# A change to a kernel

A Trainium2 kernel in raw Bass. Each change is traced through the code before it is run; then its result is given, and at the end why.

## The inputs

The reference program's inputs, by name, type and shape:

~~~text
x: float32 [2, 2048, 640]
ctx_2048: float32 [2, 77, 1024]
fside_Bx4x4_0: float32 [2, 4, 4]
L0_xattn_w_q: float32 [640, 640]
L0_xattn_w_k: float32 [1024, 640]
L0_xattn_w_v: float32 [1024, 640]
L0_xattn_w_k_ip: float32 [1024, 640]
L0_xattn_w_v_ip: float32 [1024, 640]
L0_xattn_w_out: float32 [640, 640]
L0_xattn_b_out: float32 [640]
~~~

## The kernel

This version passes the check below.

~~~python
from contextlib import ExitStack
import concourse.bass as bass
from concourse import mybir
F32 = mybir.dt.float32
F32R = mybir.dt.float32r
ALU = mybir.AluOpType
ACT = mybir.ActivationFunctionType
AX_X = mybir.AxisListType.X
P = 128
BATCH, SEQ, D, C = 2, 2048, 640, 1024
HEADS, DH = 20, 32
DUMMY, IP = 4, 4
TOKENS = 77
TEXT = TOKENS - DUMMY - IP
IMG = DUMMY + IP
IMG_PAD = 32
CTX_COLS = 2 * TEXT + IMG_PAD
BOXES = 4
GRID_W, GRID_H = 64, 32
NEG = -10000.0
SCALE = float(DH) ** -0.5
KD = D // P
KC = C // P
SQ = 32
KEYS = 96
KB = KEYS // SQ
QB = P // SQ
HG = P // DH
GW = HG * TOKENS
W = 512
QT = W // P
TILES = SEQ // W
UNITS = BATCH * TILES * KD
AHEAD_Q, AHEAD_S = 2, 1
LATE = KD
K_SLOTS, V_SLOTS, AHEAD_K = 2, 3, 2
V_SLOT, V_ROUND = (0, 1, 2, 0, 2), (0, 0, 0, 1, 1)
V_OLD = {3: 0, 4: 2}
V_OLD_STEP = {2: 3, 3: 4}
X_JOBS = {0: (0, 1, 2), 1: (3, 4)}
FIRST_X_STEPS = (1, 2)
WO_JOBS = {4: (0,), 5: (1,), 6: (2,), 7: (3,), 8: (4,)}
BEHIND_OUT = KD + 1
def xattn_kernel(nc, x, ctx, bbox, grid, eye, w_q, w_k, w_v, w_k_ip, w_v_ip, w_out, b_out, out):
    es = ExitStack()
    at = {}
    LINE, ROW = 64, W * 4
    top = [-(-nc.sbuf_base // ROW) * ROW]
    def sb(name, shape, dt=F32):
        at[name] = top[0]
        n = 4
        for s in shape[1:]:
            n *= s
        top[0] += -(-n // LINE) * LINE
        assert top[0] <= nc.sbuf_usable_end, (name, top[0], nc.sbuf_usable_end)
        return nc.alloc_sbuf_tensor_at(name, shape, dt, offset=at[name])
    def over(name, owner, shape, offset=0):
        return nc.alloc_sbuf_tensor_at(name, shape, F32, offset=at[owner] + offset)
    def sem(name):
        return es.enter_context(nc.semaphore(name))
    with es:
        x_hi = sb("x_hi", [P, BATCH, KD, W], F32R)
        x_lo = sb("x_lo", [P, BATCH, KD, W], F32R)
        o_hi = sb("o_hi", [P, BATCH, KD, W], F32R)
        o_lo = sb("o_lo", [P, BATCH, KD, W], F32R)
        prob_k = sb("prob_k", [P, 2, QB, QT * HG, SQ])
        prob = sb("prob", [P, 2, QT * HG, KEYS])
        prob_t = sb("prob_t", [P, 2, KB, QT * HG, SQ])
        q = sb("q", [P, 2, W])
        assert top[0] % ROW == 0
        wq_hi = sb("wq_hi", [P, KD, D], F32R)
        wq_lo = sb("wq_lo", [P, KD, D], F32R)
        wo_hi = sb("wo_hi", [P, KD, D], F32R)
        wo_lo = sb("wo_lo", [P, KD, D], F32R)
        stage = sb("stage", [P, KD, D])
        v = sb("v", [P, BATCH, D])
        k = sb("k", [P, BATCH, KD, TOKENS])
        eye_sb = sb("eye_sb", [P, P + BATCH * IMG])
        ident = eye_sb[:, 0:P]
        fold = eye_sb[:, P:P + BATCH * IMG].rearrange("p (b n) -> p b n", b=BATCH)
        vt = sb("vt", [P, BATCH, TOKENS])
        mask = sb("mask", [P, BATCH, TILES, QT, IMG])
        bias = sb("bias", [P, KD])
        box = sb("box", [P, BATCH, BOXES, 4])
        grid_sb = sb("grid_sb", [P, 1 + TILES * QT])
        text_max = sb("text_max", [P, 2, QT, HG])
        img_max = sb("img_max", [P, 2, QT, HG])
        den = sb("den", [P, 2, 2, QT * HG])
        rden = sb("rden", [P, 2, 2, QT * HG])
        scratch = sb("scratch", [P, BATCH * TILES * QT * (2 * BOXES + 1) + 2 * BATCH * BOXES])
        img_part = sb("img_part", [P, 2, P])
        res = sb("res", [P, 2, W])
        half = KD * W * 4
        x0_raw = over("x0_raw", "o_lo", [P, KD, W])
        wk_raw = over("wk_raw", "o_hi", [P, K_SLOTS, KC, P], half)
        wki_raw = over("wki_raw", "o_lo", [P, K_SLOTS, KC, P], half)
        wv_raw = over("wv_raw", "wo_hi", [P, V_SLOTS, KC, P])
        wvi_raw = over("wvi_raw", "wo_lo", [P, V_SLOTS, KC, P])
        ctx_sb = over("ctx_sb", "res", [P, KC, CTX_COLS])
        assert at["res"] + KC * CTX_COLS * 4 <= nc.sbuf_usable_end
        ps = es.enter_context(nc.psum_tensor("ps", [P, 8, 512], F32))
        Q_BANK, OUT_BANK, O_BANK = 4, 5, 7
        LAST_BANKS = [6, 0, 1, 2, 3]
        WARM_BANK, WARM = 3, 11
        V_BANK, PART_COL = 6, 256
        K_BANKS = [5, 6, 5, 5, 5]
        K_PART_BANKS = [6, 6, 5, 5, 5]
        k_places = [ps[:, bank, 0:BATCH * TOKENS].rearrange("p (b n) -> p b n", b=BATCH) for bank in K_BANKS]
        v_place = ps[:, V_BANK, 0:BATCH * TOKENS].rearrange("p (b n) -> p b n", b=BATCH)
        v_turned = ps[0:TOKENS, V_BANK, 0:BATCH * P].rearrange("p (b n) -> p b n", b=BATCH)
        stage_loaded = [sem(f"stage_loaded{k}") for k in range(KD)]
        stage_hi = sem("stage_hi")
        stage_lo = sem("stage_lo")
        x0_loaded = [sem(f"x0_loaded{k}") for k in range(KD)]
        x0_hi = sem("x0_hi")
        x0_lo = sem("x0_lo")
        grid_loaded = sem("grid_loaded")
        eye_loaded = sem("eye_loaded")
        bias_loaded = sem("bias_loaded")
        ctx_loaded = sem("ctx_loaded")
        wk_loaded = [sem(f"wk_loaded{s}") for s in range(K_SLOTS)]
        wk0_loaded = [sem(f"wk0_loaded{h}") for h in range(2)]
        wki_loaded = [sem(f"wki_loaded{s}") for s in range(K_SLOTS)]
        wv_loaded = [sem(f"wv_loaded{s}") for s in range(V_SLOTS)]
        wvi_loaded = [sem(f"wvi_loaded{s}") for s in range(V_SLOTS)]
        k_part_made = sem("k_part_made")
        k_part_copied = sem("k_part_copied")
        v_part_made = sem("v_part_made")
        v_part_copied = sem("v_part_copied")
        zeros_set = sem("zeros_set")
        mask_step = sem("mask_step")
        kt_made = sem("kt_made")
        k_copied = sem("k_copied")
        vt_made = sem("vt_made")
        vt_copied = sem("vt_copied")
        v_made = sem("v_made")
        v_copied = sem("v_copied")
        q_made = sem("q_made")
        q_copied = sem("q_copied")
        scores_made = sem("scores_made")
        scores_used = sem("scores_used")
        text_max_done = sem("text_max_done")
        img_max_done = sem("img_max_done")
        shifted = sem("shifted")
        exp_done = sem("exp_done")
        sums_done = sem("sums_done")
        rden_done = sem("rden_done")
        prob_done = sem("prob_done")
        turned = sem("turned")
        moved = [sem(f"moved{k}") for k in range(2)]
        o_made = sem("o_made")
        o_hi_done = sem("o_hi_done")
        o_lo_done = sem("o_lo_done")
        out_made = sem("out_made")
        res_loaded = [sem(f"res_loaded{k}") for k in range(2)]
        late_loaded = [sem(f"late_loaded{k}") for k in range(LATE)]
        finished = sem("finished")
        stored = [sem(f"stored{k}") for k in range(2)]
        def place(c):
            return (c // KD) % BATCH, c // (BATCH * KD), c % KD
        def turns(prologue, step, epilogue):
            prologue()
            for c in range(UNITS):
                step(c)
            epilogue()
        def exists(c):
            return 0 <= c < UNITS
        def is_early(c):
            return c < KD
        def is_late(c):
            return c >= UNITS - LATE
        def moves(c):
            return 16 * QB * KB * (c // 2 + 1)
        def q_bank(c):
            return O_BANK if c == 1 else Q_BANK
        def out_bank(c):
            return Q_BANK if c == UNITS - BEHIND_OUT - 1 else OUT_BANK
        def out_tile(c):
            if is_late(c):
                k = c - (UNITS - LATE)
                return stage[:, k, 0:W], late_loaded[k], 16
            return res[:, c % 2, :], res_loaded[c % 2], 16 * (c // 2 + 1)
        def step_jobs(c):
            if c in WO_JOBS:
                jobs = [("w_out", g) for g in WO_JOBS[c]]
            else:
                jobs = []
            first = c - c % KD + KD
            return [("x", first + k) for k in X_JOBS.get(c % KD, ()) if exists(first + k)] + jobs
        JOBS = [("w_q", g) for g in range(KD)] + [j for c in range(UNITS) for j in step_jobs(c)]
        NUMBER = {job: n for n, job in enumerate(JOBS)}
        block = es.enter_context(nc.Block())
        @block.sync
        def _(sp):
            def load(job):
                what, n = job
                src, width = {"w_q": (w_q, D), "w_out": (w_out, D), "x": (x, W)}[what]
                number = NUMBER[job]
                if number >= KD:
                    sp.wait_ge(stage_lo, number - KD + 1)
                sp.dma_start(stage[:, number % KD, 0:width], src[n]).then_inc(stage_loaded[number % KD], 16)
            def load_k(g, dst, src, loaded):
                if g >= K_SLOTS:
                    sp.wait_ge(kt_made, g - K_SLOTS + 1)
                sp.dma_start(dst[:, g % K_SLOTS, :, :], src[g]).then_inc(loaded[g % K_SLOTS], 16)
            def load_v(g, dst, src, loaded):
                if g in V_OLD:
                    sp.wait_ge(vt_made, V_OLD[g] + 1)
                sp.dma_start(dst[:, V_SLOT[g], :, :], src[g]).then_inc(loaded[V_SLOT[g]], 16)
            def move(c, kb):
                sp.wait_ge(turned, c + 1)
                if c >= 2:
                    sp.wait_ge(o_made, c - 1)
                for a in range(QB):
                    sp.dma_start(prob_k[SQ * kb:SQ * kb + SQ, c % 2, a, :, :],
                                 prob_t[SQ * a:SQ * a + SQ, c % 2, kb, :, :]).then_inc(moved[c % 2], 16)
            def residual(c):
                tile, loaded, _ = out_tile(c)
                if c < 2:
                    sp.wait_ge(vt_made, KD)
                elif is_late(c):
                    sp.wait_ge(stage_lo, len(JOBS))
                else:
                    sp.wait_ge(stored[c % 2], 16 * (c // 2))
                sp.dma_start(tile, x[c]).then_inc(loaded, 16)
            def store(c):
                sp.wait_ge(finished, c + 1)
                sp.dma_start(out[c], out_tile(c)[0]).then_inc(stored[c % 2], 16)
            def prologue():
                load(("w_q", 0))
                for kt in range(KD):
                    sp.dma_start(x0_raw[:, kt, :], x[kt]).then_inc(x0_loaded[kt], 16)
                load(("w_q", 1))
                sp.dma_start(ctx_sb[:, :, :], ctx).then_inc(ctx_loaded, 16)
                load_k(0, wki_raw, w_k_ip, wki_loaded)
                for half in range(2):
                    kts = slice(KC // 2 * half, KC // 2 * half + KC // 2)
                    sp.dma_start(wk_raw[:, 0, kts, :], w_k[0].rearrange("p (k n) -> p k n", n=P)[:, kts, :]).then_inc(wk0_loaded[half], 16)
                sp.dma_start(grid_sb[:, :], grid).then_inc(grid_loaded, 16)
                sp.dma_start(box[:, :, :, :], bbox).then_inc(grid_loaded, 16)
                sp.dma_start(eye_sb[:, :], eye).then_inc(eye_loaded, 16)
                load_k(1, wk_raw, w_k, wk_loaded)
                load_k(1, wki_raw, w_k_ip, wki_loaded)
                load(("w_q", 2))
                load_v(0, wv_raw, w_v, wv_loaded)
                load_k(2, wk_raw, w_k, wk_loaded)
                load_k(2, wki_raw, w_k_ip, wki_loaded)
                load(("w_q", 3))
                load_v(0, wvi_raw, w_v_ip, wvi_loaded)
                load(("w_q", 4))
                load_k(3, wk_raw, w_k, wk_loaded)
                load_k(3, wki_raw, w_k_ip, wki_loaded)
                load_k(4, wk_raw, w_k, wk_loaded)
                load_k(4, wki_raw, w_k_ip, wki_loaded)
                load_v(1, wv_raw, w_v, wv_loaded)
                load_v(1, wvi_raw, w_v_ip, wvi_loaded)
            def step(c):
                if exists(c - BEHIND_OUT - 1):
                    store(c - BEHIND_OUT - 1)
                for job in step_jobs(c):
                    load(job)
                if c == 1:
                    load_v(2, wv_raw, w_v, wv_loaded)
                    load_v(2, wvi_raw, w_v_ip, wvi_loaded)
                    sp.dma_start(bias[:, :], b_out).then_inc(bias_loaded, 16)
                if c in V_OLD_STEP:
                    load_v(V_OLD_STEP[c], wv_raw, w_v, wv_loaded)
                    load_v(V_OLD_STEP[c], wvi_raw, w_v_ip, wvi_loaded)
                if exists(c - BEHIND_OUT + 1):
                    residual(c - BEHIND_OUT + 1)
                for kb in range(2):
                    move(c, kb)
            def epilogue():
                for c in range(UNITS - LATE, UNITS):
                    residual(c)
                for c in range(UNITS - BEHIND_OUT - 1, UNITS):
                    store(c)
                    if c + 2 < UNITS - LATE:
                        residual(c + 2)
                for k in range(2):
                    sp.wait_ge(stored[k], 16 * (UNITS // 2))
            turns(prologue, step, epilogue)
        @block.gpsimd
        def _(pool):
            def low(job):
                what, n = job
                slot = stage[:, NUMBER[job] % KD, :]
                pool.wait_ge(stage_hi, NUMBER[job] + 1)
                if what == "x":
                    b, _, kt = place(n)
                    nc.gpsimd.tensor_tensor(x_lo[:, b, kt, :], slot[:, 0:W], x_hi[:, b, kt, :].bitcast(F32),
                                            ALU.subtract).then_inc(stage_lo, 1)
                else:
                    hi, lo = {"w_q": (wq_hi, wq_lo), "w_out": (wo_hi, wo_lo)}[what]
                    nc.gpsimd.tensor_tensor(lo[:, n, :], slot, hi[:, n, :].bitcast(F32), ALU.subtract).then_inc(stage_lo, 1)
            def prologue():
                pool.wait_ge(stage_lo, 2)
                low(("w_q", 2))
            def step(c):
                par = c % 2
                pool.wait_ge(rden_done, c + 1)
                e = prob[:, par, :, :]
                nc.gpsimd.tensor_tensor(e[:, :, 0:TEXT], e[:, :, 0:TEXT],
                                        rden[:, par, 0, :].unsqueeze(2).to_broadcast([P, QT * HG, TEXT]), ALU.mult)
                nc.gpsimd.tensor_tensor(e[:, :, TEXT:TOKENS], e[:, :, TEXT:TOKENS],
                                        rden[:, par, 1, :].unsqueeze(2).to_broadcast([P, QT * HG, IMG]),
                                        ALU.mult).then_inc(prob_done, 1)
                if c < 2:
                    low(("w_q", 3 + c))
                if c - 1 in FIRST_X_STEPS:
                    for job in step_jobs(c - 2):
                        low(job)
                elif c > max(FIRST_X_STEPS):
                    for job in step_jobs(c - 1):
                        low(job)
            turns(prologue, step, lambda: None)
        @block.scalar
        def _(act):
            def high(job):
                what, n = job
                number = NUMBER[job]
                slot = stage[:, number % KD, :]
                act.wait_ge(stage_loaded[number % KD], 16 * (number // KD + 1))
                if what == "x":
                    b, _, kt = place(n)
                    if n >= 2 * KD:
                        act.wait_ge(q_made, (n // KD - 1) * KD)
                    nc.scalar.activation(x_hi[:, b, kt, :], slot[:, 0:W], ACT.Copy).then_inc(stage_hi, 1)
                else:
                    hi = {"w_q": wq_hi, "w_out": wo_hi}[what]
                    nc.scalar.activation(hi[:, n, :], slot, ACT.Copy).then_inc(stage_hi, 1)
            def copy_q(c):
                act.wait_ge(q_made, c + 1)
                if c >= 2:
                    act.wait_ge(scores_made, c - 1)
                nc.scalar.activation(q[:, c % 2, :], ps[:, q_bank(c), :], ACT.Copy, scale=SCALE).then_inc(q_copied, 1)
            def exp(c):
                act.wait_ge(shifted, c + 1)
                nc.scalar.activation(prob[:, c % 2, :, 0:TOKENS], prob[:, c % 2, :, 0:TOKENS], ACT.Exp).then_inc(exp_done, 1)
            def move_rest(c):
                act.wait_ge(turned, c + 1)
                if c >= 2:
                    act.wait_ge(o_made, c - 1)
                for a in range(QB):
                    act.dma_start(prob_k[2 * SQ:2 * SQ + SQ // 2, c % 2, a, :, :],
                                  prob_t[SQ * a:SQ * a + SQ // 2, c % 2, 2, :, :]).then_inc(moved[c % 2], 16)
            def copy_k_part(g):
                act.wait_ge(k_part_made, g + 1)
                nc.scalar.activation(img_part[:, 0, :], ps[:, K_PART_BANKS[g], PART_COL:PART_COL + P], ACT.Copy).then_inc(k_part_copied, 1)
            def copy_v_part(g):
                act.wait_ge(v_part_made, g + 1)
                nc.scalar.activation(img_part[:, 1, :], ps[:, V_BANK, PART_COL:PART_COL + P], ACT.Copy).then_inc(v_part_copied, 1)
            def copy_k(g):
                act.wait_ge(kt_made, g + 1)
                nc.scalar.activation(k[:, :, g, :], k_places[g], ACT.Copy).then_inc(k_copied, 1)
            def copy_vt(g):
                act.wait_ge(vt_made, g + 1)
                if g > 0:
                    act.wait_ge(v_made, g)
                nc.scalar.activation(vt[:, :, :], v_place, ACT.Copy).then_inc(vt_copied, 1)
            def copy_v(g):
                act.wait_ge(v_made, g + 1)
                nc.scalar.activation(v[0:TOKENS, :, P * g:P * g + P], v_turned, ACT.Copy).then_inc(v_copied, 1)
            def o_high(c):
                b, t, g = place(c)
                act.wait_ge(o_made, c + 1)
                if c >= 2 * KD:
                    act.wait_ge(out_made, (c // KD - 1) * KD)
                nc.scalar.activation(o_hi[:, b, g, :], ps[:, O_BANK, :], ACT.Copy).then_inc(o_hi_done, 1)
            def prologue():
                high(("w_q", 0))
                for kt in range(KD):
                    act.wait_ge(x0_loaded[kt], 16)
                    nc.scalar.activation(x_hi[:, 0, kt, :], x0_raw[:, kt, :], ACT.Copy).then_inc(x0_hi, 1)
                high(("w_q", 1))
                copy_q(0)
                copy_k_part(0)
                copy_k(0)
                copy_q(1)
                high(("w_q", 2))
                copy_k_part(1)
                exp(0)
                copy_k(1)
                copy_k_part(2)
                high(("w_q", 3))
            def step(c):
                if c <= KD:
                    if c + AHEAD_K < KD:
                        copy_k(c + AHEAD_K)
                    if c > 0:
                        copy_v_part(c - 1)
                    if c > 2:
                        o_high(c - 2)
                    if c > 0:
                        copy_vt(c - 1)
                        copy_v(c - 1)
                    if c == 0:
                        copy_q(c + AHEAD_Q)
                    exp(c + AHEAD_S)
                    if c > 0:
                        copy_q(c + AHEAD_Q)
                    if c == 2:
                        o_high(c - 2)
                    if c in FIRST_X_STEPS:
                        for job in step_jobs(c - 1):
                            high(job)
                    if c + AHEAD_K + 1 < KD:
                        copy_k_part(c + AHEAD_K + 1)
                else:
                    o_high(c - 2)
                    if exists(c + AHEAD_S):
                        exp(c + AHEAD_S)
                    if exists(c + AHEAD_Q):
                        copy_q(c + AHEAD_Q)
                if c == 0:
                    high(("w_q", 4))
                move_rest(c)
                if c > max(FIRST_X_STEPS):
                    for job in step_jobs(c):
                        high(job)
            def epilogue():
                for c in range(UNITS - 2, UNITS):
                    o_high(c)
            turns(prologue, step, epilogue)
        @block.vector
        def _(dve):
            def shift_text(c):
                b, t, g = place(c)
                par = c % 2
                s = ps[:, 0:HG, 0:GW].rearrange("p h (q k) -> p q h k", k=TOKENS)
                e = prob[:, par, :, :].rearrange("p (q h) k -> p q h k", h=HG)
                dve.wait_ge(scores_made, c + 1)
                nc.vector.tensor_reduce(text_max[:, par, :, :], s[:, :, :, 0:TEXT], AX_X, ALU.max).then_inc(text_max_done, 1)
                if c >= 2:
                    dve.wait_ge(turned, c - 1)
                nc.vector.tensor_tensor(e[:, :, :, TEXT:TOKENS], s[:, :, :, TEXT:TOKENS],
                                        mask[:, b, t, :, :].unsqueeze(2).to_broadcast([P, QT, HG, IMG]), ALU.add)
                dve.wait_ge(text_max_done, c + 1)
                nc.vector.tensor_tensor(e[:, :, :, 0:TEXT], s[:, :, :, 0:TEXT],
                                        text_max[:, par, :, :].unsqueeze(3).to_broadcast([P, QT, HG, TEXT]),
                                        ALU.subtract).then_inc(scores_used, 1)
            def shift_img(c):
                par = c % 2
                e = prob[:, par, :, TEXT:TOKENS]
                m = img_max[:, par, :, :].rearrange("p q h -> p (q h)")
                dve.wait_ge(scores_used, c + 1)
                nc.vector.tensor_reduce(m, e, AX_X, ALU.max).then_inc(img_max_done, 1)
                dve.wait_ge(img_max_done, c + 1)
                nc.vector.tensor_tensor(e, e, m.unsqueeze(2).to_broadcast([P, QT * HG, IMG]),
                                        ALU.subtract).then_inc(shifted, 1)
            def sums(c):
                par = c % 2
                e = prob[:, par, :, :]
                dve.wait_ge(exp_done, c + 1)
                nc.vector.tensor_reduce(den[:, par, 0, :], e[:, :, 0:TEXT], AX_X, ALU.add)
                nc.vector.tensor_reduce(den[:, par, 1, :], e[:, :, TEXT:TOKENS], AX_X, ALU.add).then_inc(sums_done, 1)
                dve.wait_ge(sums_done, c + 1)
                if c >= 2:
                    dve.wait_ge(prob_done, c - 1)
                nc.vector.reciprocal(rden[:, par, :, :], den[:, par, :, :]).then_inc(rden_done, 1)
            def turn(c):
                dve.wait_ge(prob_done, c + 1)
                if c >= 2:
                    dve.wait_ge(moved[c % 2], moves(c - 2))
                nc.vector.transpose(prob_t[:, c % 2, :, :, :].rearrange("p k n r -> p n k r"),
                                    prob[:, c % 2, :, :].rearrange("p n (k r) -> p n k r", r=SQ)).then_inc(turned, 1)
            def o_low(c):
                b, t, g = place(c)
                dve.wait_ge(o_hi_done, c + 1)
                nc.vector.tensor_tensor(o_lo[:, b, g, :], ps[:, O_BANK, :], o_hi[:, b, g, :].bitcast(F32),
                                        ALU.subtract).then_inc(o_lo_done, 1)
            def finish(c, bank=None):
                tile, loaded, n = out_tile(c)
                dve.wait_ge(out_made, c + 1)
                dve.wait_ge(loaded, n)
                if c == 0:
                    dve.wait_ge(bias_loaded, 16)
                if bank is None:
                    bank = out_bank(c)
                nc.vector.scalar_tensor_tensor(out=tile, in0=ps[:, bank, :],
                                               scalar=bias[:, c % KD:c % KD + 1], in1=tile,
                                               op0=ALU.add, op1=ALU.add).then_inc(finished, 1)
            def masks():
                steps = [0]
                def then(ins):
                    steps[0] += 1
                    ins.then_inc(mask_step, 1)
                    dve.wait_ge(mask_step, steps[0])
                blocks = [P, BATCH, TILES * QT, BOXES]
                gx = grid_sb[:, 0:1]
                gy = grid_sb[:, 1:].unsqueeze(1).unsqueeze(3).to_broadcast(blocks)
                cells = BATCH * TILES * QT
                inside = scratch[:, 0:cells * BOXES].rearrange("p (b t m) -> p b t m", b=BATCH, m=BOXES)
                test = scratch[:, cells * BOXES:2 * cells * BOXES].rearrange("p (b t m) -> p b t m", b=BATCH, m=BOXES)
                any_in = scratch[:, 2 * cells * BOXES:2 * cells * BOXES + cells].rearrange("p (b t) -> p b t", b=BATCH)
                in_x = scratch[:, 2 * cells * BOXES + cells:].rearrange("p (s b m) -> p s b m", s=2, b=BATCH)
                edge = [box[:, :, :, k] for k in range(4)]
                m = mask[:, :, :, :, :].rearrange("p b t q k -> p b (t q) k")
                dve.wait_ge(grid_loaded, 32)
                nc.vector.tensor_scalar(in_x[:, 0], edge[0], gx, None, ALU.is_le)
                nc.vector.tensor_scalar(in_x[:, 1], edge[2], gx, None, ALU.is_ge)
                nc.vector.tensor_tensor(inside, gy, edge[1].unsqueeze(2).to_broadcast(blocks), ALU.is_ge)
                then(nc.vector.tensor_tensor(test, gy, edge[3].unsqueeze(2).to_broadcast(blocks), ALU.is_le))
                nc.vector.tensor_tensor(in_x[:, 0], in_x[:, 0], in_x[:, 1], ALU.mult)
                then(nc.vector.tensor_tensor(inside, inside, test, ALU.mult))
                then(nc.vector.tensor_tensor(inside, inside, in_x[:, 0].unsqueeze(2).to_broadcast(blocks), ALU.mult))
                nc.vector.tensor_scalar(m[:, :, :, DUMMY:IMG], inside, -NEG, NEG, ALU.mult, ALU.add)
                then(nc.vector.tensor_reduce(any_in, inside, AX_X, ALU.max))
                then(nc.vector.tensor_scalar(m[:, :, :, 0:DUMMY], any_in.unsqueeze(3).to_broadcast([P, BATCH, TILES * QT, DUMMY]),
                                             NEG, None, ALU.mult))
            def w_q_low(g):
                dve.wait_ge(stage_hi, g + 1)
                nc.vector.tensor_tensor(wq_lo[:, g, :], stage[:, g, :], wq_hi[:, g, :].bitcast(F32),
                                        ALU.subtract).then_inc(stage_lo, 1)
            def prologue():
                nc.vector.memset(q[:, 0, 0:P], 0.0).then_inc(zeros_set, 1)
                nc.vector.memset(prob[:, :, :, TOKENS:KEYS], 0.0)
                w_q_low(0)
                for kt in range(KD):
                    dve.wait_ge(x0_hi, kt + 1)
                    nc.vector.tensor_tensor(x_lo[:, 0, kt, :], x0_raw[:, kt, :], x_hi[:, 0, kt, :].bitcast(F32),
                                            ALU.subtract).then_inc(x0_lo, 1)
                w_q_low(1)
                masks()
                shift_text(0)
                shift_img(0)
                sums(0)
            def step(c):
                if exists(c + AHEAD_S):
                    shift_text(c + AHEAD_S)
                    shift_img(c + AHEAD_S)
                if c > 2:
                    o_low(c - 2)
                turn(c)
                if exists(c + AHEAD_S):
                    sums(c + AHEAD_S)
                if c == 2:
                    o_low(c - 2)
                if exists(c - BEHIND_OUT):
                    finish(c - BEHIND_OUT)
            def epilogue():
                finish(UNITS - BEHIND_OUT)
                for c in range(UNITS - 2, UNITS):
                    o_low(c)
                for c in range(UNITS - KD, UNITS):
                    finish(c, LAST_BANKS[c % KD])
            turns(prologue, step, epilogue)
        @block.tensor
        def _(pe):
            whole = range(3 * KD)
            def product(bank, w_hi, w_lo, m_hi, m_lo, b, g, n, by_kind=True):
                kind, kt = divmod(n, KD) if by_kind else (n % 3, n // 3)
                w, m = ((w_hi, m_hi), (w_lo, m_hi), (w_hi, m_lo))[kind]
                return nc.tensor.matmul(ps[:, bank, :], w[:, g, P * kt:P * kt + P], m[:, b, kt, :],
                                        start=(n == 0), stop=(n == 3 * KD - 1))
            def make_q(c, part):
                b, t, g = place(c)
                for n in part:
                    if n == 0:
                        if c >= 2:
                            pe.wait_ge(q_copied, c)
                        if c < KD:
                            pe.wait_ge(stage_hi, NUMBER[("w_q", c)] + 1)
                        elif g == 0:
                            pe.wait_ge(stage_hi, NUMBER[("x", c + KD - 1)] + 1)
                    if c == 0 and n % 3 == 0:
                        pe.wait_ge(x0_hi, n // 3 + 1)
                    if c >= KD and g == 0 and n == 2 * KD:
                        pe.wait_ge(stage_lo, NUMBER[("x", c + KD - 1)] + 1)
                    if c < KD and n == (1 if c == 0 else KD):
                        pe.wait_ge(stage_lo, NUMBER[("w_q", c)] + 1)
                    if c == 0 and n % 3 == 2:
                        pe.wait_ge(x0_lo, n // 3 + 1)
                    last = product(q_bank(c), wq_hi, wq_lo, x_hi, x_lo, b, g, n, c > 0)
                    if n == 3 * KD - 1:
                        last.then_inc(q_made, 1)
            def make_scores(c):
                b, t, g = place(c)
                pe.wait_ge(q_copied, c + 1)
                if c < KD:
                    pe.wait_ge(k_copied, c + 1)
                if c >= 1:
                    pe.wait_ge(scores_used, c)
                for n in range(QT):
                    for j in range(HG):
                        rows = slice(DH * j, DH * j + DH)
                        for half in range(2):
                            at = P // 2 * half
                            last = nc.tensor.matmul(ps[at:at + P // 2, j, TOKENS * n:TOKENS * n + TOKENS],
                                                    q[rows, c % 2, P * n + at:P * n + at + P // 2],
                                                    k[rows, b, g, :], start=True, stop=True)
                last.then_inc(scores_made, 1)
            def make_o(c):
                b, t, g = place(c)
                pe.wait_ge(moved[c % 2], moves(c))
                if c < KD:
                    pe.wait_ge(v_copied, c + 1)
                if c >= 1:
                    pe.wait_ge(o_lo_done, c)
                p_k = prob_k[0:TOKENS, c % 2, :, :, :].rearrange("p a (n h) r -> p n a h r", h=HG)
                for j in range(HG):
                    last = nc.tensor.matmul(ps[DH * j:DH * j + DH, O_BANK, :],
                                            v[0:TOKENS, b, P * g + DH * j:P * g + DH * j + DH], p_k[:, :, :, j, :],
                                            start=True, stop=True)
                last.then_inc(o_made, 1)
            def make_out(c, part=whole):
                b, t, g = place(c)
                if part[0] == 0:
                    if c < KD:
                        pe.wait_ge(stage_hi, NUMBER[("w_out", g)] + 1)
                    if c == 0:
                        pe.wait_ge(k_copied, KD)
                        pe.wait_ge(o_hi_done, KD - 1)
                    elif out_bank(c) == Q_BANK:
                        pe.wait_ge(q_copied, UNITS)
                    else:
                        pe.wait_ge(finished, c if out_bank(c - 1) == OUT_BANK else c - 1)
                for n in part:
                    if g == 0 and n == KD - 1:
                        pe.wait_ge(o_hi_done, c + KD)
                    if c < KD and n == KD:
                        pe.wait_ge(stage_lo, NUMBER[("w_out", g)] + 1)
                    if g == 0 and n >= 2 * KD:
                        pe.wait_ge(o_lo_done, c + n - 2 * KD + 1)
                    last = product(out_bank(c), wo_hi, wo_lo, o_hi, o_lo, b, g, n)
                    if n == 3 * KD - 1:
                        last.then_inc(out_made, 1)
            def make_last(g, kts):
                pe.wait_ge(o_lo_done, UNITS - KD + kts[-1] + 1)
                for n in whole[3 * kts[0]:3 * kts[-1] + 3]:
                    last = product(LAST_BANKS[g], wo_hi, wo_lo, o_hi, o_lo, BATCH - 1, g, n, False)
                if kts[-1] == KD - 1:
                    last.then_inc(out_made, 1)
            def text_part(dst, raw, kts=range(KC)):
                for kt in kts:
                    text = ctx_sb[:, kt, 0:BATCH * TEXT].rearrange("p (b n) -> p b n", b=BATCH)
                    nc.tensor.matmul(dst[:, :, 0:TEXT], raw[:, kt, :], text, start=(kt == 0), stop=(kt == KC - 1))
            def image_part(bank, raw, made):
                for kt in range(KC):
                    rows = slice(IMG_PAD * (kt % 4), IMG_PAD * (kt % 4) + IMG_PAD)
                    last = nc.tensor.matmul(ps[rows, bank, PART_COL:PART_COL + P], ctx_sb[:, kt, BATCH * TEXT:CTX_COLS],
                                            raw[:, kt, :], start=(kt < 4), stop=(kt >= 4))
                last.then_inc(made, 1)
            def k_text(g, kts=range(KC)):
                if g == 0:
                    pe.wait_ge(wk0_loaded[kts[0] * 2 // KC], 16)
                else:
                    pe.wait_ge(wk_loaded[g % K_SLOTS], 16 * ((g + 1) // K_SLOTS))
                if g == 1:
                    pe.wait_ge(k_part_copied, 1)
                if g >= 2:
                    pe.wait_ge(k_copied, g if g > 2 else 1)
                text_part(k_places[g], wk_raw[:, g % K_SLOTS, :, :], kts)
            def k_image(g):
                pe.wait_ge(wki_loaded[g % K_SLOTS], 16 * (g // K_SLOTS + 1))
                image_part(K_PART_BANKS[g], wki_raw[:, g % K_SLOTS, :, :], k_part_made)
            def k_fold(g):
                if g == 0:
                    pe.wait_ge(eye_loaded, 16)
                pe.wait_ge(k_part_copied, g + 1)
                nc.tensor.matmul(k_places[g][:, :, TEXT:TOKENS], img_part[:, 0, :], fold,
                                 start=True, stop=True).then_inc(kt_made, 1)
            def v_text(g):
                pe.wait_ge(wv_loaded[V_SLOT[g]], 16 * (V_ROUND[g] + 1))
                if g >= 1:
                    pe.wait_ge(v_copied, g)
                text_part(v_place, wv_raw[:, V_SLOT[g], :, :])
            def v_image(g):
                pe.wait_ge(wvi_loaded[V_SLOT[g]], 16 * (V_ROUND[g] + 1))
                image_part(V_BANK, wvi_raw[:, V_SLOT[g], :, :], v_part_made)
            def v_fold(g):
                pe.wait_ge(v_part_copied, g + 1)
                nc.tensor.matmul(v_place[:, :, TEXT:TOKENS], img_part[:, 1, :], fold, start=True, stop=True).then_inc(vt_made, 1)
            def v_turn(g):
                pe.wait_ge(vt_copied, g + 1)
                for b in range(BATCH):
                    last = nc.tensor.transpose(v_turned[:, b, :], vt[:, b, :], ident)
                last.then_inc(v_made, 1)
            def prologue():
                pe.wait_ge(zeros_set, 1)
                for n in range(WARM):
                    nc.tensor.matmul(ps[:, WARM_BANK, 0:P], q[:, 0, 0:P], q[:, 0, 0:P], start=True, stop=True)
                make_q(0, whole)
                make_q(1, whole[0:7])
                pe.wait_ge(ctx_loaded, 16)
                k_image(0)
                for half in range(2):
                    k_text(0, range(KC // 2 * half, KC // 2 * half + KC // 2))
                k_fold(0)
                make_q(1, whole[7:11])
                make_scores(0)
                make_q(1, whole[11:15])
                k_text(1)
                k_image(1)
                k_text(2)
                k_fold(1)
                k_image(2)
            def early_step(c):
                make_scores(c + AHEAD_S)
                if c > 2:
                    make_o(c - 2)
                if c + AHEAD_K < KD:
                    k_fold(c + AHEAD_K)
                if c == 0:
                    make_q(c + AHEAD_Q, whole)
                else:
                    if c < 3:
                        v_text(c - 1)
                    v_image(c - 1)
                    make_q(c + AHEAD_Q, whole[0:4])
                    v_fold(c - 1)
                    make_q(c + AHEAD_Q, whole[4:9])
                    v_turn(c - 1)
                    make_q(c + AHEAD_Q, whole[9:15])
                if c == 2:
                    make_o(c - 2)
                if c < 2:
                    k_text(c + AHEAD_K + 1)
                    k_image(c + AHEAD_K + 1)
                elif c < KD:
                    v_text(c)
            def late_step(c):
                if exists(c + AHEAD_S):
                    make_scores(c + AHEAD_S)
                make_o(c - 2)
                make_out(c - BEHIND_OUT)
            def step(c):
                if c <= KD:
                    early_step(c)
                elif c >= UNITS - AHEAD_Q:
                    late_step(c)
                elif c == BEHIND_OUT:
                    make_out(0, whole[0:KD - 1])
                    make_scores(c + AHEAD_S)
                    make_o(c - 2)
                    make_q(c + AHEAD_Q, whole)
                    make_out(0, whole[KD - 1:])
                else:
                    make_scores(c + AHEAD_S)
                    make_o(c - 2)
                    make_q(c + AHEAD_Q, whole)
                    make_out(c - BEHIND_OUT)
            def epilogue():
                make_out(UNITS - BEHIND_OUT)
                make_o(UNITS - 2)
                pe.wait_ge(scores_used, UNITS)
                for g in range(KD - 1):
                    make_last(g, range(0, KD - 2))
                make_o(UNITS - 1)
                for g in range(KD - 1):
                    make_last(g, range(KD - 2, KD - 1))
                for g in range(KD - 1):
                    make_last(g, range(KD - 1, KD))
                make_last(KD - 1, range(0, KD))
            turns(prologue, step, epilogue)
def kernel(x, ctx_2048, fside_Bx4x4_0, L0_xattn_w_q, L0_xattn_w_k, L0_xattn_w_v, L0_xattn_w_k_ip,
           L0_xattn_w_v_ip, L0_xattn_w_out, L0_xattn_b_out):
    import numpy as np
    import concourse.bacc as bacc
    from concourse.bass_utils import run_bass_kernel_spmd
    xs = np.arange(GRID_W, dtype=np.float32) / np.float32(GRID_W - 1)
    ys = np.arange(GRID_H, dtype=np.float32) / np.float32(GRID_H - 1)
    p = np.arange(P)
    blocks = np.arange(TILES * QT)
    grid = np.concatenate([xs[p % GRID_W][:, None], ys[2 * blocks[None, :] + p[:, None] // GRID_W]], axis=1)
    def blocks_of(w):
        return np.asarray(w).reshape(-1, P, KD, P).transpose(2, 1, 0, 3).reshape(KD, P, -1)
    tokens = np.asarray(ctx_2048).reshape(BATCH, TOKENS, KC, P).transpose(3, 2, 0, 1)
    text = tokens[:, :, :, 0:TEXT].reshape(P, KC, BATCH * TEXT)
    fold = ((p % IMG_PAD)[:, None] == np.arange(BATCH * IMG)).reshape(P, BATCH, IMG)
    image = tokens[:, :, :, TEXT:].reshape(P, KC, BATCH * IMG)
    arrays = {
        "x": np.asarray(x).reshape(BATCH, TILES, W, KD, P).transpose(1, 0, 3, 4, 2).reshape(UNITS, P, W),
        "ctx": np.concatenate([text, image, np.zeros((P, KC, IMG_PAD - BATCH * IMG), np.float32)], axis=2),
        "bbox": np.broadcast_to(np.asarray(fside_Bx4x4_0)[None], (P, BATCH, BOXES, 4)),
        "grid": grid,
        "eye": np.concatenate([np.eye(P), fold.reshape(P, -1)], axis=1).astype(np.float32),
        "w_q": blocks_of(L0_xattn_w_q), "w_k": blocks_of(L0_xattn_w_k), "w_v": blocks_of(L0_xattn_w_v),
        "w_k_ip": blocks_of(L0_xattn_w_k_ip), "w_v_ip": blocks_of(L0_xattn_w_v_ip), "w_out": blocks_of(L0_xattn_w_out),
        "b_out": np.asarray(L0_xattn_b_out).reshape(KD, P).T,
    }
    arrays = {k: np.ascontiguousarray(a) for k, a in arrays.items()}
    nc = bacc.Bacc("TRN2", target_bir_lowering=False, num_devices=1)
    args = {k: nc.dram_tensor(f"in_{k}", a.shape, F32, kind="ExternalInput").ap() for k, a in arrays.items()}
    out = nc.dram_tensor("out_tiles", (UNITS, P, W), F32, kind="ExternalOutput").ap()
    xattn_kernel(nc, **args, out=out)
    r = run_bass_kernel_spmd(nc, [{f"in_{k}": a for k, a in arrays.items()}], core_ids=[0])
    got = np.asarray(r.results[0]["out_tiles"])
    return np.ascontiguousarray(got.reshape(TILES, BATCH, KD, P, W).transpose(1, 0, 4, 2, 3).reshape(BATCH, SEQ, D))
~~~

## The check

Each version is built for the chip and then run in the instruction-level simulator with its race detector on. The run must end, and the outputs must be finite and agree with the reference within bounds. A version can fail by a data race, a semaphore race, a deadlock, NaN or inf, wrong values, a read of memory that it has not written, or a refusal by the build. The simulator fills memory that was never written with NaN and refuses most reads of bytes that still belong to an earlier tile.

## Change 1, to the kernel above

~~~diff
--- before.py
+++ after.py
@@ -101,6 +101,7 @@
         ps = es.enter_context(nc.psum_tensor("ps", [P, 8, 512], F32))
         Q_BANK, OUT_BANK, O_BANK = 4, 5, 7
         LAST_BANKS = [6, 0, 1, 2, 3]
+        FINAL_BANKS = [3, 4]
         WARM_BANK, WARM = 3, 11
         V_BANK, PART_COL = 6, 256
         K_BANKS = [5, 6, 5, 5, 5]
@@ -226,6 +227,10 @@
             def store(c):
                 sp.wait_ge(finished, c + 1)
                 sp.dma_start(out[c], out_tile(c)[0]).then_inc(stored[c % 2], 16)
+            def store_half(half):
+                cols = slice(W // 2 * half, W // 2 * half + W // 2)
+                sp.wait_ge(finished, UNITS + half)
+                sp.dma_start(out[UNITS - 1][:, cols], stage[:, LATE - 1, cols]).then_inc(stored[1], 16)
             def prologue():
                 load(("w_q", 0))
                 for kt in range(KD):
@@ -273,12 +278,14 @@
             def epilogue():
                 for c in range(UNITS - LATE, UNITS):
                     residual(c)
-                for c in range(UNITS - BEHIND_OUT - 1, UNITS):
+                for c in range(UNITS - BEHIND_OUT - 1, UNITS - 1):
                     store(c)
                     if c + 2 < UNITS - LATE:
                         residual(c + 2)
-                for k in range(2):
-                    sp.wait_ge(stored[k], 16 * (UNITS // 2))
+                for half in range(2):
+                    store_half(half)
+                sp.wait_ge(stored[0], 16 * (UNITS // 2))
+                sp.wait_ge(stored[1], 16 * (UNITS // 2 + 1))
             turns(prologue, step, epilogue)
         @block.gpsimd
         def _(pool):
@@ -480,6 +487,16 @@
                 nc.vector.scalar_tensor_tensor(out=tile, in0=ps[:, bank, :],
                                                scalar=bias[:, c % KD:c % KD + 1], in1=tile,
                                                op0=ALU.add, op1=ALU.add).then_inc(finished, 1)
+            def finish_half(half):
+                c = UNITS - 1
+                cols = slice(W // 2 * half, W // 2 * half + W // 2)
+                dve.wait_ge(out_made, UNITS + half)
+                if half == 0:
+                    dve.wait_ge(late_loaded[LATE - 1], 16)
+                tile = stage[:, LATE - 1, cols]
+                nc.vector.scalar_tensor_tensor(out=tile, in0=ps[:, FINAL_BANKS[half], cols],
+                                               scalar=bias[:, c % KD:c % KD + 1], in1=tile,
+                                               op0=ALU.add, op1=ALU.add).then_inc(finished, 1)
             def masks():
                 steps = [0]
                 def then(ins):
@@ -542,8 +559,10 @@
                 finish(UNITS - BEHIND_OUT)
                 for c in range(UNITS - 2, UNITS):
                     o_low(c)
-                for c in range(UNITS - KD, UNITS):
+                for c in range(UNITS - KD, UNITS - 1):
                     finish(c, LAST_BANKS[c % KD])
+                for half in range(2):
+                    finish_half(half)
             turns(prologue, step, epilogue)
         @block.tensor
         def _(pe):
@@ -631,6 +650,15 @@
                     last = product(LAST_BANKS[g], wo_hi, wo_lo, o_hi, o_lo, BATCH - 1, g, n, False)
                 if kts[-1] == KD - 1:
                     last.then_inc(out_made, 1)
+            def make_final(half):
+                cols = slice(W // 2 * half, W // 2 * half + W // 2)
+                g = KD - 1
+                for n in whole:
+                    kind, kt = n % 3, n // 3
+                    w, o = ((wo_hi, o_hi), (wo_lo, o_hi), (wo_hi, o_lo))[kind]
+                    last = nc.tensor.matmul(ps[:, FINAL_BANKS[half], cols], w[:, g, P * kt:P * kt + P], o[:, BATCH - 1, kt, cols],
+                                            start=(n == 0), stop=(n == 3 * KD - 1))
+                last.then_inc(out_made, 1)
             def text_part(dst, raw, kts=range(KC)):
                 for kt in kts:
                     text = ctx_sb[:, kt, 0:BATCH * TEXT].rearrange("p (b n) -> p b n", b=BATCH)
@@ -681,15 +709,15 @@
                 for n in range(WARM):
                     nc.tensor.matmul(ps[:, WARM_BANK, 0:P], q[:, 0, 0:P], q[:, 0, 0:P], start=True, stop=True)
                 make_q(0, whole)
-                make_q(1, whole[0:7])
+                make_q(1, whole[0:9])
                 pe.wait_ge(ctx_loaded, 16)
                 k_image(0)
                 for half in range(2):
                     k_text(0, range(KC // 2 * half, KC // 2 * half + KC // 2))
                 k_fold(0)
-                make_q(1, whole[7:11])
+                make_q(1, whole[9:12])
                 make_scores(0)
-                make_q(1, whole[11:15])
+                make_q(1, whole[12:15])
                 k_text(1)
                 k_image(1)
                 k_text(2)
@@ -751,7 +779,10 @@
                     make_last(g, range(KD - 2, KD - 1))
                 for g in range(KD - 1):
                     make_last(g, range(KD - 1, KD))
-                make_last(KD - 1, range(0, KD))
+                pe.wait_ge(o_lo_done, UNITS)
+                pe.wait_ge(finished, UNITS - BEHIND_OUT)
+                for half in range(2):
+                    make_final(half)
             turns(prologue, step, epilogue)
 def kernel(x, ctx_2048, fside_Bx4x4_0, L0_xattn_w_q, L0_xattn_w_k, L0_xattn_w_v, L0_xattn_w_k_ip,
            L0_xattn_w_v_ip, L0_xattn_w_out, L0_xattn_b_out):
~~~

### Trace

1. The hunks in order.
 a. `FINAL_BANKS = [3, 4]`: two PSUM banks for the last output unit.
 b. `store_half(half)` on the SP queue: waits `finished`, stores 256 columns of `stage[:, 4, cols]` into `out[39]`, increments `stored[1]`.
 c. SP epilogue: the `store` loop stops at unit 38, two `store_half` follow, and the final wait on `stored[1]` becomes 16 * 21.
 d. `finish_half(half)` on VectorE: waits `out_made`, reads half of bank 3 or 4, adds bias and residual in `stage[:, 4, cols]`, increments `finished`.
 e. VectorE epilogue: `finish` covers units 35..38, then the two halves.
 f. `make_final(half)` on TensorE: 15 matmuls of 256 columns into `FINAL_BANKS[half]`, increments `out_made`.
 g. TensorE prologue: `make_q(1)` is cut as 0:9, 9:12, 12:15 in place of 0:7, 7:11, 11:15.
 h. TensorE epilogue: `make_last(4, range(0, 5))` becomes waits on `o_lo_done` 40 and `finished` 34, then two `make_final`.

2. Constants: UNITS = 2·4·5 = 40, KD = 5, LATE = 5, BEHIND_OUT = 6. Late units are 35..39. `out_bank(c)` is bank 4 only for c = 33, otherwise bank 5.

3. Count of `out_made`. `make_out` runs for units 0..33 in the steps (step 39 gives `make_out(33)`) and for 34 in the epilogue: 35 increments. `make_last(g, range(4, 5))` for g = 0..3 brings 39. `make_final(0)` brings 40 and `make_final(1)` 41. `finish(35..38)` waits for 36..39, and `dve.wait_ge(out_made, UNITS + half)` waits for 40 and 41. Each threshold is met by exactly its own product; TensorE alone increments, on the matmul itself, and matmuls complete in program order.

4. Count of `finished`. VectorE gives units 0..38, which is 39, then 40 and 41 from the halves. `sp.wait_ge(finished, UNITS + half)` asks for 40 and 41. `store(38)` asks for 39. The counts agree.

5. Count of `stored[1]`. Odd units 1..37 make 19 stores, and two halves make 21, total 336 = 16·(20 + 1). `stored[0]` has units 0, 2, .. 38, which is 20 stores, 320. Could a half's increments satisfy an earlier wait on `stored[1]` too soon? The other waits are in `residual(c)` for c below 35, the largest odd one being `residual(33)` at 16·16 = 256; SP issues it in step 38, long before the halves. At that point units 1..31 are the odd stores issued: step 38 stores unit 31, the sixteenth, so 256 means all of them landed. In the epilogue `c + 2 < 35` with c from 33 is never true, so the shortened loop drops no residual.

6. Bank 3: is an older reader still active when `make_final(0)` starts? Bank 3 last held score head 3 of unit 39, read by `shift_text(39)` on VectorE. The epilogue line `pe.wait_ge(scores_used, UNITS)` stands before the first `make_last`, hence before `make_final`. The increment sits on the last of the three readers in that engine's strict FIFO. No `make_last` with g ≤ 3 uses bank 3, since `LAST_BANKS` gives 6, 0, 1, 2. Nothing else touches the bank in the tail.

7. Bank 4 is the new resident. Earlier users are `make_q` with `copy_q` through unit 39, and `make_out(33)` with `finish(33)`.
 - `copy_q(39)`: `make_out(33)` took `pe.wait_ge(q_copied, UNITS)`, so ScalarE's last read is ordered before anything TensorE does later.
 - `finish(33)` is called in VectorE's step 39 (39 − 6), as the 34th increment. `pe.wait_ge(finished, UNITS - BEHIND_OUT)` is 34, exactly that one. Asking for 33 would have left a race; 34 closes it.

8. Do TensorE and VectorE meet in one bank during the tail? While `finish_half(0)` reads bank 3, TensorE writes bank 4. While `make_final(0)` writes bank 3, VectorE reads at most banks 5, 6, 0, 1, 2. The Trainium skill's PSUM page makes same-bank access by two engines an error even at disjoint columns; separate banks for the halves avoid that.

9. Can the new wait on `finished` 34 deadlock? `finish(33)` needs `out_made` 34, made in step 39, and `res_loaded[1]` from `residual(33)` in SP's step 38. `residual(33)` needs stores through unit 31, already finished. VectorE's step 39 also has `turn(39)`, which needs `prob_done` 40 from GpSimd and none of the epilogue's products. `o_lo_done` 40 needs `o_low(39)`, after `finish(34)` (`out_made` 35, early in the epilogue) and after `make_o(39)`, issued before `make_final`. The removed `make_last(4)` had taken the same `o_lo_done` 40. No cycle appears.

10. Values in `make_final`. `n % 3, n // 3` with the tuple of three pairs gives hi·hi, lo·hi, hi·lo for each kt 0..4, 15 matmuls; `start` at n = 0, `stop` at n = 14. Weights use g = 4, moving operand `o[:, 1, kt, cols]`, the right batch for unit 39 (39 // 5 = 7, 7 % 2 = 1). Are `o_hi` and `o_lo` complete? `o_lo_done` 40 implies `o_hi_done` 40, since `o_low` waits on it. The `first_mm` clear spans the bank holding the output, so bank 3's clear cannot reach bank 4.

11. Operand rules. Both matmul operands stay F32R, 256 columns, fp32 output in one bank. `finish_half` has one PSUM tensor input, one SBUF tensor input and a `[P, 1]` bias column 4, all from partition 0. Output equals `in1` exactly, elementwise. The name `half` is a parameter or a local loop variable in every new place, so the outer `half = KD * W * 4` is not disturbed; it is used only earlier, in the overlays.

12. Stage slot 4, columns 0:512. `residual(39)` loads it on `late_loaded[4]`, after `stage_lo` reached the whole job count. `finish_half(0)` waits 16 on it; `finish_half(1)` runs later on the same engine, so the landing covers it as well. Could the DMA of `store_half(0)` meet VectorE's write in `finish_half(1)`? One reads bytes 0..1023 of each row, the other writes 1024..2047: disjoint. The DRAM halves are disjoint too, and `out[39]` is written nowhere else now.

13. The prologue split. `make_q(1)` goes by kind: n = 0..4 hi·hi, 5..9 lo·hi, 10..14 hi·lo. The first piece now reaches n = 8; the added n = 7, 8 read `wq_lo[:, 1]` and `x_hi` kt 2, 3. `pe.wait_ge(stage_lo, 2)` stands at n = 5, and all `x_hi` blocks were awaited by `make_q(0)`. n = 10, 11, now in the second piece in place of 10 alone, read `x_lo`, awaited through `x0_lo` 5. The pieces cover 0..14 once, in order.

14. Bank 7 stays open across `k_image(0)` in bank 6, `k_text(0)` and `k_fold(0)` in bank 5, and scores in banks 0..3. None clears bank 7. `make_o(0)` comes much later. The `q_made` 2 increment still precedes `k_text(1)`, so `copy_q(1)` on ScalarE finds it without a new wait.

15. Weighing. Counts, banks and waits all agree, and no fault was found. The riskiest new access is `make_final(1)` writing bank 4, which had held unit 33's output; `pe.wait_ge(finished, UNITS - BEHIND_OUT)` closes it, together with the earlier `q_copied` wait. The forecast is a pass, with small residual doubt about builder checks not printed.

Verdict before the run: it passes the check (chance of passing: 95 in 100).

### Result

The version passed the check. It also gave the right result on a Trainium2 chip.

## Why change 1 passed

A near version failed with a data race:

~~~text
PsumBankConflict: PSUM bank conflict (core 0): DVE READ(ps) and the earlier PE WRITE(ps) both use PSUM bank 3, partitions 0-31, and nothing orders them: the earlier instruction is PE instruction #2846 and engine DVE is only synchronized with PE instructions through #2831.
Prior Instruction I-6020 :  PE Matmult out=[dt.float32@ps_set+1792:[[4096, 128], [1, 256]]] in=[dt.float32r@o_lo_52_set+4864:[[5120, 128], [1, 256]], dt.float32r@wo_hi_59_set+3072:[[3200, 128], [1, 128]]] start_tensor_calc=False stop_tensor_calc=True tile_size=(128, 128) tile_position=(0, 0)  update:S[out_made]++1
[cut]
~~~

From that version to this one:

~~~diff
--- before.py
+++ after.py
@@ -102,4 +102,5 @@
         Q_BANK, OUT_BANK, O_BANK = 4, 5, 7
         LAST_BANKS = [6, 0, 1, 2, 3]
+        FINAL_BANKS = [3, 4]
         WARM_BANK, WARM = 3, 11
         V_BANK, PART_COL = 6, 256
@@ -494,5 +495,5 @@
                     dve.wait_ge(late_loaded[LATE - 1], 16)
                 tile = stage[:, LATE - 1, cols]
-                nc.vector.scalar_tensor_tensor(out=tile, in0=ps[:, LAST_BANKS[c % KD], cols],
+                nc.vector.scalar_tensor_tensor(out=tile, in0=ps[:, FINAL_BANKS[half], cols],
                                                scalar=bias[:, c % KD:c % KD + 1], in1=tile,
                                                op0=ALU.add, op1=ALU.add).then_inc(finished, 1)
@@ -656,5 +657,5 @@
                     kind, kt = n % 3, n // 3
                     w, o = ((wo_hi, o_hi), (wo_lo, o_hi), (wo_hi, o_lo))[kind]
-                    last = nc.tensor.matmul(ps[:, LAST_BANKS[g], cols], w[:, g, P * kt:P * kt + P], o[:, BATCH - 1, kt, cols],
+                    last = nc.tensor.matmul(ps[:, FINAL_BANKS[half], cols], w[:, g, P * kt:P * kt + P], o[:, BATCH - 1, kt, cols],
                                             start=(n == 0), stop=(n == 3 * KD - 1))
                 last.then_inc(out_made, 1)
@@ -780,4 +781,5 @@
                     make_last(g, range(KD - 1, KD))
                 pe.wait_ge(o_lo_done, UNITS)
+                pe.wait_ge(finished, UNITS - BEHIND_OUT)
                 for half in range(2):
                     make_final(half)
~~~

The weakest place is the tail, where TensorE computes the second half while VectorE reads the first. `finish_half(0)` starts once `out_made` is 40, which `make_final(0)` brings, and nothing then holds TensorE back from `make_final(1)`. `FINAL_BANKS = [3, 4]` keeps them apart: VectorE reads bank 3 while TensorE writes bank 4.

The near version used `LAST_BANKS[c % KD]` and `LAST_BANKS[g]`, bank 3 for both halves. Its message shows the result. The matmul writes from element 1792 = 3·512 + 256, the second half of bank 3, and carries `out_made`. PE #2846 lies 15 after #2831, the length of one `make_final`, so VectorE was synchronized with the first half only. The columns were disjoint; the bank was not. The deciding rule is in the message and in the Trainium skill's PSUM page: two engines must not use one bank and quadrant at once, whatever the columns.

Bank 4 brings an older reader, `finish(33)`, the 34th increment of `finished`. `pe.wait_ge(finished, UNITS - BEHIND_OUT)` asks for 34, and `make_out(33)` had already waited for `q_copied` 40. Bank 4 without that wait was not run; by the code, `pe.wait_ge(o_lo_done, UNITS)` just before it already covers `finish(33)`, which VectorE runs ahead of `o_low(39)`. In bank 3, `pe.wait_ge(scores_used, UNITS)` covers the last scores.

The trace in hindsight. One sentence proves to be false: step 7 says that asking for 33 would have left a race. `make_final` also stands behind `pe.wait_ge(o_lo_done, UNITS)`, whose last increment is `o_low(39)`; VectorE issues that after `finish(33)` in its in-order queue, as step 9 itself nearly notes, so the read of bank 4 was ordered already and the wait for 34 only states it directly. Step 8 decided the case: it set `finish_half(0)` in bank 3 against `make_final(1)` in bank 4 and named the hazard at disjoint columns, which is what the near version met. Step 7 rightly named `finish(33)`, the 34th increment, as the last reader of bank 4 to be awaited. Recounted, 35 + 4 + 2 gives 41 for `out_made`, 39 + 2 gives 41 for `finished`, and 19 + 2 stores give 336 on `stored[1]`. No step rested on left-out lines; the doubt kept about builder checks is settled by the pass, and the chip run was right as well.

To carry over. When a last PSUM product is split so that one engine reads the first half while TensorE makes the second, check that the halves lie in different banks, since disjoint columns do not suffice. Then check that TensorE waits for the last reader of the bank newly taken.
